# A change to a kernel

A Trainium2 kernel in Tile for eight cores. Each change is traced through the code before it is run; then its result is given, and at the end why.

## The inputs

From the reference program:

~~~python
kernel_name = 'mk_flamingo_gated_d1_seqx_r2_091c78'
~~~

The reference program's inputs, by name, type and shape, before any split over the cores:

~~~text
x: bfloat16 [16, 256, 512]
ctx_1024: bfloat16 [16, 256, 512]
g_xattn: bfloat16 [1]
g_ffn: bfloat16 [1]
L0_xattn_Wq: bfloat16 [512, 512]
L0_xattn_Wk: bfloat16 [512, 512]
L0_xattn_Wv: bfloat16 [512, 512]
L0_xattn_Wo: bfloat16 [512, 512]
L0_xattn_bo: bfloat16 [512]
L0_ffn_router_w: bfloat16 [512, 8]
L0_ffn_w_gate: bfloat16 [8, 512, 256]
L0_ffn_w_up: bfloat16 [8, 512, 256]
L0_ffn_w_down: bfloat16 [8, 256, 512]
L0_ffn_ws_gate: bfloat16 [512, 512]
L0_ffn_ws_up: bfloat16 [512, 512]
L0_ffn_ws_down: bfloat16 [512, 512]
~~~

## The kernel

This version passes the check below.

~~~python
from concourse import mybir, bass
from concourse.masks import make_identity
BF = mybir.dt.bfloat16
F32 = mybir.dt.float32
AF = mybir.ActivationFunctionType
ALU = mybir.AluOpType
AX = mybir.AxisListType
SCALE = float(1.0 / (32.0 ** 0.5))
NEG = -1.0e30
def input_shard_spec():
    cores = ("core_a", "core_b", "hbm")
    return {"x": (cores, None, None), "ctx_1024": (cores, None, None)}
def kernel(tc, ins, outs):
    nc = tc.nc
    x, ctx, out = ins["x"], ins["ctx_1024"], outs[0]
    from contextlib import ExitStack
    with ExitStack() as st:
        sb = st.enter_context(tc.sbuf_pool(name="sb", bufs=1))
        wk = st.enter_context(tc.sbuf_pool(name="wk", bufs=2))
        ps = st.enter_context(tc.psum_pool(name="ps", bufs=1))
        def bank(dtype=F32, shape=None, tag="m", bufs=2, name="m"):
            return ps.tile(shape or [128, 512], dtype, tag=tag, bufs=bufs, name=name)
        every = []
        PE = mybir.EngineType.PE
        warm = sb.tile([128, 512], BF, name="warm")
        nc.vector.memset(warm[:], 0.0)
        half = sb.tile([128, 4], F32, name="half")
        nc.vector.memset(half[:], -0.5)
        tdum = sb.tile([128, 1], F32, name="tdum")
        nc.scalar.activation(out=tdum[:], in_=half[:, 0:1], func=AF.Exp)
        ident = sb.tile([128, 128], BF, name="ident")
        make_identity(nc, ident[:])
        maskU = sb.tile([128, 2, 128], BF, name="maskU")
        nc.gpsimd.memset(maskU[:], 0.0)
        nc.gpsimd.affine_select(
            out=maskU[:], in_=maskU[:], pattern=[[0, 2], [-1, 128]], compare_op=ALU.is_ge,
            fill=NEG, base=0, channel_multiplier=1,
        )
        xs = sb.tile([128, 4, 512], BF, name="xs")
        cs = sb.tile([128, 4, 512], BF, name="cs", tag="cw0")
        cv = ctx.rearrange("b (t p) d -> p (b t) d", p=128)
        xv = x.rearrange("b (t p) d -> p (b t) d", p=128)
        wrawT = {
            "k": sb.tile([128, 8, 512], BF, name="wrawkq", tag="big0"),
            "v": sb.tile([128, 8, 512], BF, name="wrawvo", tag="big1"),
        }
        wTt = {
            "k": sb.tile([128, 8, 512], BF, name="wTkq", tag="big2"),
            "v": sb.tile([128, 8, 512], BF, name="wTvo", tag="big3"),
        }
        def wslot(d, n):
            return d["k" if n in "kq" else "v"][:, 0:4, :] if n in "kv" else d["k" if n in "kq" else "v"][:, 4:8, :]
        wraw = {n: wslot(wrawT, n) for n in "kqvo"}
        wT = {n: wslot(wTt, n) for n in "kqvo"}
        gx = sb.tile([128, 2], BF, name="gx")
        bo = sb.tile([128, 512], BF, name="bo")
        rw = sb.tile([128, 4, 8], BF, name="rw")
        wsg = sb.tile([128, 4, 512], BF, name="wsg")
        wsu = sb.tile([128, 4, 512], BF, name="wsu")
        wsd = sb.tile([128, 4, 512], BF, name="wsd")
        def ldw(eng, n):
            eng.dma_start(out=wraw[n], in_=ins[f"L0_xattn_W{n}"].rearrange("(a p) d -> p a d", p=128))
        nc.sync.dma_start(out=cs[:, 0:2, :], in_=cv[:, 0:2, :])
        nc.scalar.dma_start(out=xs[:, 0:2, :], in_=xv[:, 0:2, :])
        ldw(nc.sync, "k")
        ldw(nc.scalar, "v")
        ldw(nc.sync, "q")
        nc.scalar.dma_start(out=cs[:, 2:4, :], in_=cv[:, 2:4, :])
        nc.sync.dma_start(out=xs[:, 2:4, :], in_=xv[:, 2:4, :])
        nc.gpsimd.dma_start(out=gx[:, 0:1], in_=ins["g_xattn"].rearrange("(a o) -> a o", a=1).broadcast_to([128, 1]))
        nc.gpsimd.dma_start(out=gx[:, 1:2], in_=ins["g_ffn"].rearrange("(a o) -> a o", a=1).broadcast_to([128, 1]))
        nc.gpsimd.dma_start(out=rw[:], in_=ins["L0_ffn_router_w"].rearrange("(a p) e -> p a e", p=128))
        nc.gpsimd.dma_start(out=bo[:], in_=ins["L0_xattn_bo"].rearrange("(a o) -> a o", a=1).broadcast_to([128, 512]))
        ldw(nc.sync, "o")
        nc.sync.dma_start(out=wsg[:], in_=ins["L0_ffn_ws_gate"].rearrange("(a p) f -> p a f", p=128))
        nc.sync.dma_start(out=wsu[:], in_=ins["L0_ffn_ws_up"].rearrange("(a p) f -> p a f", p=128))
        wg, wu, wd = [], [], []
        for e in range(8):
            g = sb.tile([128, 4, 256], BF, name=f"wg{e}")
            u = sb.tile([128, 4, 256], BF, name=f"wu{e}")
            nc.sync.dma_start(out=g[:], in_=ins["L0_ffn_w_gate"][e].rearrange("(a p) f -> p a f", p=128))
            nc.sync.dma_start(out=u[:], in_=ins["L0_ffn_w_up"][e].rearrange("(a p) f -> p a f", p=128))
            wg.append(g)
            wu.append(u)
        nc.sync.dma_start(out=wsd[:], in_=ins["L0_ffn_ws_down"].rearrange("(a p) f -> p a f", p=128))
        for e in range(8):
            d = sb.tile([128, 2, 512], BF, name=f"wd{e}")
            nc.sync.dma_start(out=d[:], in_=ins["L0_ffn_w_down"][e].rearrange("(a p) d -> p a d", p=128))
            wd.append(d)
        def evac(out_ap, in_ap, eng):
            if eng == "a":
                nc.scalar.copy(out=out_ap, in_=in_ap)
            else:
                nc.vector.tensor_copy(out=out_ap, in_=in_ap)
        def layernorm(src, nt, name, dst):
            mv = sb.tile([128, nt, 2], F32, name=f"mv{name}")
            for t in range(nt):
                bs = wk.tile([128, 6], F32, name="bs")
                nc.vector.bn_stats(out=bs[:], in_=src[:, t, :])
                nc.vector.bn_aggr(out=mv[:, t, :], in_=bs[:])
            rs = sb.tile([128, nt], F32, name=f"rs{name}")
            nc.vector.tensor_scalar(out=rs[:], in0=mv[:, :, 1], scalar1=1e-5, scalar2=None, op0=ALU.add)
            nc.gpsimd.tensor_tensor(out=rs[:], in0=rs[:], in1=half[:, 0:nt], op=ALU.pow)
            for t in range(nt):
                nc.vector.tensor_scalar(
                    out=dst[:, t, :], in0=src[:, t, :], scalar1=mv[:, t, 0:1], scalar2=rs[:, t : t + 1],
                    op0=ALU.subtract, op1=ALU.mult,
                )
        def transpose_tok(src, dst, eng, tag="m"):
            pt = bank(BF, [128, 4, 256], tag=tag)
            for kd in range(4):
                for t in range(2):
                    nc.tensor.transpose(pt[:, kd, t * 128 : (t + 1) * 128], src[:, t, kd * 128 : (kd + 1) * 128], ident[:])
            if eng == "b":
                evac(dst[:, 0:2, :], pt[:, 0:2, :], "v")
                evac(dst[:, 2:4, :], pt[:, 2:4, :], "a")
            else:
                evac(dst[:], pt[:], eng)
        def transpose_w(n, tag, eng):
            for half_ in range(2):
                pt = bank(BF, [128, 2, 512], tag=tag)
                for k2 in range(2):
                    kd = half_ * 2 + k2
                    for og in range(4):
                        nc.tensor.transpose(pt[:, k2, og * 128 : (og + 1) * 128], wraw[n][:, og, kd * 128 : (kd + 1) * 128], ident[:])
                evac(wT[n][:, half_ * 2 : half_ * 2 + 2, :], pt[:], eng[half_])
                yield 530
        qT = [sb.tile([128, 4, 256], BF, name=f"qT{b}") for b in range(2)]
        kT = [sb.tile([128, 4, 256], BF, name=f"kT{b}") for b in range(2)]
        cT = [sb.tile([128, 4, 256], BF, name=f"cT{b}") for b in range(2)]
        xT = [sb.tile([128, 4, 256], BF, name=f"xT{b}") for b in range(2)]
        vA = [sb.tile([128, 2, 16, 33], BF, name=f"vA{b}") for b in range(2)]
        xn = sb.tile([128, 4, 512], BF, name="xn", tag="cw1")
        for b in range(2):
            nc.gpsimd.memset(vA[b][:, :, :, 32:33], 1.0)
        def proj_T(n, b, hp, eng, tag="m"):
            src, dst = (cT[b], kT[b]) if n == "k" else (xT[b], qT[b])
            p = bank(F32, [128, 2, 256], tag=tag)
            for o2 in range(2):
                og = hp * 2 + o2
                for kd in range(4):
                    nc.tensor.matmul(
                        p[:, o2, :], lhsT=wT[n][:, kd, og * 128 : (og + 1) * 128], rhs=src[:, kd, :],
                        start=(kd == 0), stop=(kd == 3),
                    )
                if o2 == 0:
                    yield 525
            dv = dst[:, hp * 2 : hp * 2 + 2, :]
            if n == "k":
                evac(dv, p[:], eng)
            elif eng == "a":
                nc.scalar.mul(out=dv, in_=p[:], mul=SCALE)
            else:
                nc.vector.tensor_scalar(out=dv, in0=p[:], scalar1=SCALE, scalar2=None, op0=ALU.mult)
            yield 525
        def proj_v(b, t, eng, tag="m"):
            p = bank(tag=tag)
            for kd in range(4):
                nc.tensor.matmul(
                    p[:], lhsT=cT[b][:, kd, t * 128 : (t + 1) * 128], rhs=wT["v"][:, kd, :],
                    start=(kd == 0), stop=(kd == 3),
                )
                if kd == 1:
                    yield 525
            evac(vA[b][:, t, :, 0:32], p[:].rearrange("p (h d) -> p h d", h=16), eng)
            yield 525
        def run(g):
            for _ in g:
                pass
        ysb = [sb.tile([128, 2, 512], BF, name=f"ysb{b}") for b in range(2)]
        def att_S(u):
            b, og, hf = u["id"]
            rs = (2 * hf, 2 * hf + 1)
            S = ps.tile([128, 2, 512], F32, tag="s", bufs=2, name="s")
            for i, r in enumerate(rs):
                nc.tensor.matmul(
                    S[:, i, :].rearrange("p (a k) -> p a k", a=4)[:, 0:3:2, :], lhsT=ident[:], rhs=maskU[:],
                    start=True, stop=False, skip_group_check=True,
                )
            for i, r in enumerate(rs):
                sl = slice(32 * r, 32 * r + 32)
                nc.tensor.matmul(
                    S[:, i, 0:128], lhsT=qT[b][sl, og, 0:128], rhs=kT[b][sl, og, 0:128],
                    start=False, stop=True, tile_position=(32 * r, 0), skip_group_check=True,
                )
            for i, r in enumerate(rs):
                sl = slice(32 * r, 32 * r + 32)
                nc.tensor.matmul(
                    S[:, i, 128:384], lhsT=qT[b][sl, og, 128:256], rhs=kT[b][sl, og, 0:256],
                    start=False, stop=True, tile_position=(32 * r, 0), skip_group_check=True,
                )
            m = wk.tile([128, 2, 2], F32, name="m", bufs=3)
            nc.vector.tensor_reduce(out=m[:, 0, :], in_=S[:, :, 0:128], axis=AX.X, op=ALU.max, negate=True)
            nc.vector.tensor_reduce(out=m[:, 1, :], in_=S[:, :, 128:384], axis=AX.X, op=ALU.max, negate=True)
            E_ = wk.tile([128, 2, 384], BF, name="E_", bufs=3)
            for i in range(2):
                nc.scalar.activation(out=E_[:, i, 0:128], in_=S[:, i, 0:128], func=AF.Exp, bias=m[:, 0, i : i + 1])
                nc.scalar.activation(out=E_[:, i, 128:384], in_=S[:, i, 128:384], func=AF.Exp, bias=m[:, 1, i : i + 1])
            u["E"] = E_
        def att_T(u, eng):
            pp = bank(BF, [128, 2, 384], tag="a")
            for i in range(2):
                for k3 in range(3):
                    nc.tensor.transpose(pp[:, i, k3 * 128 : (k3 + 1) * 128], u["E"][:, i, k3 * 128 : (k3 + 1) * 128], ident[:])
            u["P"] = wk.tile([128, 2, 384], BF, name="P", bufs=3)
            evac(u["P"][:], pp[:], eng)
        def att_V(u):
            b, og, hf = u["id"]
            P = u["P"]
            Y = bank(F32, [128, 2, 2, 33], tag="a")
            for i in range(2):
                h = og * 4 + 2 * hf + i
                nc.tensor.matmul(Y[:, 0, i, :], lhsT=P[:, i, 0:128], rhs=vA[b][:, 0, h, :], start=True, stop=True)
                nc.tensor.matmul(Y[:, 1, i, :], lhsT=P[:, i, 128:256], rhs=vA[b][:, 0, h, :], start=True, stop=False)
                nc.tensor.matmul(Y[:, 1, i, :], lhsT=P[:, i, 256:384], rhs=vA[b][:, 1, h, :], start=False, stop=True)
            rc = wk.tile([128, 2, 2, 1], F32, name="rc", bufs=3)
            nc.vector.reciprocal(out=rc[:], in_=Y[:, :, :, 32:33])
            nc.vector.tensor_tensor(
                out=ysb[b][:, :, (og * 4 + 2 * hf) * 32 : (og * 4 + 2 * hf + 2) * 32].rearrange("p a (h d) -> p a h d", h=2),
                in0=Y[:, :, :, 0:32], in1=rc[:].broadcast_to([128, 2, 2, 32]), op=ALU.mult,
            )
        tg = sb.tile([128, 2], F32, name="tg")
        xb = sb.tile([128, 4, 512], F32, name="xb")
        tgbo = sb.tile([128, 512], F32, name="tgbo")
        yT = [sb.tile([128, 4, 256], BF, name=f"yT{b}") for b in range(2)]
        x2 = [sb.tile([128, 2, 512], F32, name=f"x2_{b}") for b in range(2)]
        x2n = [sb.tile([128, 2, 512], BF, name=f"x2n{b}") for b in range(2)]
        x2T = [sb.tile([128, 4, 256], BF, name=f"x2T{b}") for b in range(2)]
        wbc = [None, None]
        def post_steps(b, wscale):
            def s0():
                transpose_tok(ysb[b], yT[b], "b")
            def s1(t):
                p = bank()
                for kd in range(4):
                    nc.tensor.matmul(
                        p[:], lhsT=yT[b][:, kd, t * 128 : (t + 1) * 128], rhs=wT["o"][:, kd, :],
                        start=(kd == 0), stop=(kd == 3),
                    )
                nc.vector.scalar_tensor_tensor(
                    out=x2[b][:, t, :], in0=p[:], scalar=tg[:, 0:1], in1=xb[:, 2 * b + t, :], op0=ALU.mult, op1=ALU.add
                )
                if t == 1:
                    layernorm(x2[b], 2, f"f{b}", x2n[b])
            def s2():
                transpose_tok(x2n[b], x2T[b], "b")
            wts = sb.tile([128, 2, 8], BF, name=f"wts{b}")
            def s3():
                lp = bank(F32, [128, 2, 8])
                for t in range(2):
                    for kd in range(4):
                        nc.tensor.matmul(
                            lp[:, t, :], lhsT=x2T[b][:, kd, t * 128 : (t + 1) * 128], rhs=rw[:, kd, :],
                            start=(kd == 0), stop=(kd == 3),
                        )
                lg = sb.tile([128, 2, 8], F32, name=f"lg{b}")
                nc.vector.tensor_copy(out=lg[:], in_=lp[:])
                srt = sb.tile([128, 2, 8], F32, name=f"srt{b}")
                ew = sb.tile([128, 2, 8], F32, name=f"ew{b}")
                sm = sb.tile([128, 2], F32, name=f"sm{b}")
                for t in range(2):
                    nc.vector.max(out=srt[:, t, :], in_=lg[:, t, :])
                nm = sb.tile([128, 2], F32, name=f"nm{b}")
                nc.vector.tensor_scalar(out=nm[:], in0=srt[:, :, 0], scalar1=-1.0, scalar2=None, op0=ALU.mult)
                for t in range(2):
                    nc.scalar.activation(
                        out=ew[:, t, :], in_=lg[:, t, :], func=AF.Exp, bias=nm[:, t : t + 1], accum_out=sm[:, t : t + 1]
                    )
                rsm = sb.tile([128, 2], F32, name=f"rsm{b}")
                nc.vector.reciprocal(out=rsm[:], in_=sm[:])
                for t in range(2):
                    nc.vector.scalar_tensor_tensor(
                        out=ew[:, t, :], in0=lg[:, t, :], scalar=srt[:, t, 5:6], in1=ew[:, t, :], op0=ALU.is_ge, op1=ALU.mult
                    )
                    nc.vector.tensor_scalar(
                        out=wts[:, t, :], in0=ew[:, t, :], scalar1=rsm[:, t : t + 1], scalar2=None, op0=ALU.mult
                    )
                wbc[b] = sb.tile([128, 8, 256], BF, name=f"wbc{b}", tag=f"cw{b}")
            def s4(ep):
                p = bank(F32, [128, 2, 256], tag="a")
                for e2 in range(2):
                    for t in range(2):
                        nc.tensor.matmul(
                            p[:, e2, t * 128 : (t + 1) * 128],
                            lhsT=wts[:, t, ep * 2 + e2 : ep * 2 + e2 + 1].broadcast_to([128, 128]), rhs=ident[:],
                            start=True, stop=True,
                        )
                evac(wbc[b][:, ep * 2 : ep * 2 + 2, :], p[:], "a")
            return s0, s1, s2, s3, s4
        hs = [sb.tile([128, 20, 256], BF, name=f"hs{b}") for b in range(2)]
        def glu(b, k, tanh, own, pool_scale):
            wg_, wu_, f0, dst, e = (wsg, wsu, 256 * k, 2 * k, None) if k < 2 else (wg[k - 2], wu[k - 2], 0, 2 * k, k - 2)
            if own:
                g = bank(F32, [128, 2, 256])[:]
                u = bank(F32, [128, 2, 256])[:]
            else:
                gu = ps.tile([128, 2, 2, 256], F32, tag="s", bufs=2, name="s")
                g, u = gu[:, 0], gu[:, 1]
            for w_, o in ((wg_, g), (wu_, u)):
                for ft in range(2):
                    fs = slice(f0 + ft * 128, f0 + (ft + 1) * 128)
                    for kd in range(4):
                        nc.tensor.matmul(o[:, ft, :], lhsT=w_[:, kd, fs], rhs=x2T[b][:, kd, :], start=(kd == 0), stop=(kd == 3))
                    if not (o is u and ft == 1):
                        yield 525
            s = wk.tile([128, 2, 256], BF, name="s_act", bufs=3)
            if tanh:
                th = wk.tile([128, 2, 256], F32, name="th", bufs=2)
                nc.scalar.activation(out=th[:], in_=g, func=AF.Tanh, scale=0.5)
                nc.vector.scalar_tensor_tensor(out=s[:], in0=th[:], scalar=1.0, in1=g, op0=ALU.add, op1=ALU.mult)
                sc = 0.5
            else:
                nc.scalar.activation(out=s[:], in_=g, func=AF.Silu)
                sc = 1.0
            h = hs[b][:, dst : dst + 2, :] if e is None else wk.tile([128, 2, 256], BF, name="h", bufs=3)[:]
            if tanh:
                nc.vector.scalar_tensor_tensor(out=h, in0=u, scalar=sc, in1=s[:], op0=ALU.mult, op1=ALU.mult)
            else:
                nc.vector.tensor_tensor(out=h, in0=u, in1=s[:], op=ALU.mult)
            if e is not None:
                for ft in range(2):
                    (nc.gpsimd if pool_scale else nc.vector).tensor_tensor(
                        out=hs[b][:, dst + ft, :], in0=h[:, ft, :], in1=wbc[b][:, e, :], op=ALU.mult
                    )
            yield 525
        oc = [sb.tile([128, 512], BF, name=f"oc{i}") for i in range(4)]
        def down(b, t, cols=(0, 512)):
            c0, c1 = cols
            p = bank(F32, [128, c1 - c0])
            ts_ = slice(t * 128, (t + 1) * 128)
            for j in range(20):
                rhs = wsd[:, j, c0:c1] if j < 4 else wd[(j - 4) // 2][:, (j - 4) % 2, c0:c1]
                nc.tensor.matmul(p[:], lhsT=hs[b][:, j, ts_], rhs=rhs, start=(j == 0), stop=(j == 19))
                if j % 2 == 1 and j < 19:
                    yield 525
            nc.vector.scalar_tensor_tensor(
                out=oc[2 * b + t][:, c0:c1], in0=p[:], scalar=tg[:, 1:2], in1=x2[b][:, t, c0:c1], op0=ALU.mult, op1=ALU.add
            )
            yield 525
        def chain(*gs):
            for g in gs:
                yield from g
        def call(f, *a):
            f(*a)
            yield 500
        def pump(g, ns):
            while ns > 0:
                got = next(g, None)
                if got is None:
                    return
                ns -= got
        mctx = tc.manual_schedule(engines={PE})
        mctx.__enter__()
        wps = bank()
        for _ in range(9):
            nc.tensor.matmul(wps[:], lhsT=warm[:, 0:128], rhs=warm[:], start=True, stop=True)
        transpose_tok(cs[:, 0:2, :], cT[0], "b")
        run(transpose_w("k", "a", "va"))
        layernorm(xs[:, 0:2, :], 2, "1a", xn[:, 0:2, :])
        run(proj_T("k", 0, 0, "a"))
        run(transpose_w("v", "a", "va"))
        run(proj_T("k", 0, 1, "a"))
        transpose_tok(xn[:, 0:2, :], xT[0], "b")
        run(transpose_w("q", "a", "va"))
        run(proj_v(0, 0, "a"))
        run(proj_T("q", 0, 0, "a"))
        nc.scalar.activation(out=tg[:], in_=gx[:], func=AF.Tanh)
        layernorm(xs[:, 2:4, :], 2, "1b", xn[:, 2:4, :])
        nc.gpsimd.tensor_scalar(out=tgbo[:], in0=bo[:], scalar1=tg[:, 0:1], scalar2=None, op0=ALU.mult)
        for t in range(4):
            nc.gpsimd.tensor_tensor(out=xb[:, t, :], in0=xs[:, t, :], in1=tgbo[:], op=ALU.add)
        units = [{"id": (b, og, hf)} for b in range(2) for og in range(4) for hf in range(2)]
        fill = chain(
            proj_v(0, 1, "a"), proj_T("q", 0, 1, "a"),
            call(transpose_tok, cs[:, 2:4, :], cT[1], "b"), proj_T("k", 1, 0, "a"),
            call(transpose_tok, xn[:, 2:4, :], xT[1], "b"), proj_T("q", 1, 0, "a"),
            proj_v(1, 0, "a"), proj_v(1, 1, "a"), transpose_w("o", "m", "va"),
        )
        fill2 = chain(proj_T("k", 1, 1, "a"), proj_T("q", 1, 1, "a"))
        p0 = post_steps(0, 0.5)
        p1 = post_steps(1, 1.0)
        att_S(units[0])
        pump(fill, 600)
        att_S(units[1])
        pump(fill, 1500)
        moe0 = chain(*[glu(0, k, k < 6, k < 5, True) for k in range(10)])
        for i in range(16):
            att_T(units[i], "v" if i % 2 else "a")
            if i + 2 < 16:
                if i + 2 == 8:
                    run(fill)
                att_S(units[i + 2])
            if i < 7:
                pump(fill, 600)
            elif i == 8:
                p0[0]()
            elif i == 9:
                p0[1](0)
                p0[1](1)
            elif i == 13:
                p0[2]()
                pump(moe0, 500)
                p0[3]()
            elif i >= 14:
                pump(moe0, 700)
            if i == 7 or i == 8 or i == 10:
                pump(fill2, 1050)
            att_V(units[i])
            if i < 7:
                pump(fill, 600)
            elif i >= 13:
                pump(moe0, 1000)
            if i == 15:
                p0[4](0)
                p0[4](1)
                p0[4](2)
                p0[4](3)
        pump(moe0, 1050)
        p1[0]()
        pump(moe0, 1050)
        p1[1](0)
        p1[1](1)
        pump(moe0, 4200)
        p1[2]()
        pump(moe0, 1050)
        p1[3]()
        pump(moe0, 3000)
        for ep in range(4):
            p1[4](ep)
            pump(moe0, 500)
        run(moe0)
        moe1 = chain(*[glu(1, k, False, False, False) for k in range(10)])
        pump(moe1, 4200)
        run(down(0, 0))
        run(down(0, 1))
        run(moe1)
        run(down(1, 0))
        run(down(1, 1))
        mctx.__exit__(None, None, None)
        ov = out.rearrange("(r b) (t p) d -> b t p r d", b=2, t=2)
        for c in range(4):
            every.append(sb.tile([128, 8, 512], BF, name=f"ev{c}", tag=f"big{c}"))
        for c in range(4):
            with tc.collective(replica_groups=[list(range(8))], shared_outs=[every[c][:]], sems=1) as cc:
                inc = cc.remote_dma_broadcast_einops(
                    every[c][:], oc[c][:], remote_sem=cc.sems[0], repeat="R p f -> S p R f"
                )
                cc.wait_inc(cc.sems[0], inc, acquire=[every[c][:]])
            nc.sync.dma_start(out=ov[c // 2, c % 2], in_=every[c][:])
~~~

## The check

Each version is built for the chip and then run in the instruction-level simulator with its race detector on. The run must end, and the outputs must be finite and agree with the reference within bounds. A version can fail by a data race, a semaphore race, a deadlock, NaN or inf, wrong values, a read of memory that it has not written, or a refusal by the build. The simulator fills memory that was never written with NaN and refuses most reads of bytes that still belong to an earlier tile. Tile gives a tile its slot at its first write; tiles of one tag take their slots in the order in which the code first writes them, while other ready work may be reordered; a deadlock over slots is found when the kernel is built.

## Change 1, to the kernel above

~~~diff
--- before.py
+++ after.py
@@ -58,20 +58,22 @@
         wsg = sb.tile([128, 4, 512], BF, name="wsg")
         wsu = sb.tile([128, 4, 512], BF, name="wsu")
         wsd = sb.tile([128, 4, 512], BF, name="wsd")
-        def ldw(eng, n):
-            eng.dma_start(out=wraw[n], in_=ins[f"L0_xattn_W{n}"].rearrange("(a p) d -> p a d", p=128))
+        def ldw(eng, n, o0, o1):
+            wv_ = ins[f"L0_xattn_W{n}"].rearrange("(a p) d -> p a d", p=128)
+            eng.dma_start(out=wraw[n][:, o0:o1, :], in_=wv_[:, o0:o1, :])
+        nc.scalar.dma_start(out=xs[:, 0:2, :], in_=xv[:, 0:2, :])
         nc.sync.dma_start(out=cs[:, 0:2, :], in_=cv[:, 0:2, :])
-        nc.scalar.dma_start(out=xs[:, 0:2, :], in_=xv[:, 0:2, :])
-        ldw(nc.sync, "k")
-        ldw(nc.scalar, "v")
-        ldw(nc.sync, "q")
-        nc.scalar.dma_start(out=cs[:, 2:4, :], in_=cv[:, 2:4, :])
+        for o0, o1 in ((0, 2), (2, 4)):
+            ldw(nc.sync, "k", o0, o1)
+            ldw(nc.sync, "q", o0, o1)
+            ldw(nc.sync, "v", o0, o1)
+        nc.sync.dma_start(out=cs[:, 2:4, :], in_=cv[:, 2:4, :])
         nc.sync.dma_start(out=xs[:, 2:4, :], in_=xv[:, 2:4, :])
         nc.gpsimd.dma_start(out=gx[:, 0:1], in_=ins["g_xattn"].rearrange("(a o) -> a o", a=1).broadcast_to([128, 1]))
         nc.gpsimd.dma_start(out=gx[:, 1:2], in_=ins["g_ffn"].rearrange("(a o) -> a o", a=1).broadcast_to([128, 1]))
         nc.gpsimd.dma_start(out=rw[:], in_=ins["L0_ffn_router_w"].rearrange("(a p) e -> p a e", p=128))
         nc.gpsimd.dma_start(out=bo[:], in_=ins["L0_xattn_bo"].rearrange("(a o) -> a o", a=1).broadcast_to([128, 512]))
-        ldw(nc.sync, "o")
+        ldw(nc.sync, "o", 0, 4)
         nc.sync.dma_start(out=wsg[:], in_=ins["L0_ffn_ws_gate"].rearrange("(a p) f -> p a f", p=128))
         nc.sync.dma_start(out=wsu[:], in_=ins["L0_ffn_ws_up"].rearrange("(a p) f -> p a f", p=128))
         wg, wu, wd = [], [], []
@@ -92,7 +94,7 @@
                 nc.scalar.copy(out=out_ap, in_=in_ap)
             else:
                 nc.vector.tensor_copy(out=out_ap, in_=in_ap)
-        def layernorm(src, nt, name, dst):
+        def ln_stats(src, nt, name):
             mv = sb.tile([128, nt, 2], F32, name=f"mv{name}")
             for t in range(nt):
                 bs = wk.tile([128, 6], F32, name="bs")
@@ -101,6 +103,9 @@
             rs = sb.tile([128, nt], F32, name=f"rs{name}")
             nc.vector.tensor_scalar(out=rs[:], in0=mv[:, :, 1], scalar1=1e-5, scalar2=None, op0=ALU.add)
             nc.gpsimd.tensor_tensor(out=rs[:], in0=rs[:], in1=half[:, 0:nt], op=ALU.pow)
+            return mv, rs
+        def ln_norm(src, nt, st_, dst):
+            mv, rs = st_
             for t in range(nt):
                 nc.vector.tensor_scalar(
                     out=dst[:, t, :], in0=src[:, t, :], scalar1=mv[:, t, 0:1], scalar2=rs[:, t : t + 1],
@@ -116,15 +121,20 @@
                 evac(dst[:, 2:4, :], pt[:, 2:4, :], "a")
             else:
                 evac(dst[:], pt[:], eng)
-        def transpose_w(n, tag, eng):
-            for half_ in range(2):
-                pt = bank(BF, [128, 2, 512], tag=tag)
-                for k2 in range(2):
-                    kd = half_ * 2 + k2
-                    for og in range(4):
-                        nc.tensor.transpose(pt[:, k2, og * 128 : (og + 1) * 128], wraw[n][:, og, kd * 128 : (kd + 1) * 128], ident[:])
-                evac(wT[n][:, half_ * 2 : half_ * 2 + 2, :], pt[:], eng[half_])
-                yield 530
+        def transpose_w(n, half_, tag, eng):
+            pt = bank(BF, [128, 4, 256], tag=tag)
+            for kd in range(4):
+                for o in range(2):
+                    nc.tensor.transpose(
+                        pt[:, kd, o * 128 : (o + 1) * 128], wraw[n][:, 2 * half_ + o, kd * 128 : (kd + 1) * 128], ident[:]
+                    )
+            dst = wT[n][:, :, half_ * 256 : (half_ + 1) * 256]
+            if eng == "b":
+                evac(dst[:, 0:2, :], pt[:, 0:2, :], "v")
+                evac(dst[:, 2:4, :], pt[:, 2:4, :], "a")
+            else:
+                evac(dst, pt[:], eng)
+            yield 530
         qT = [sb.tile([128, 4, 256], BF, name=f"qT{b}") for b in range(2)]
         kT = [sb.tile([128, 4, 256], BF, name=f"kT{b}") for b in range(2)]
         cT = [sb.tile([128, 4, 256], BF, name=f"cT{b}") for b in range(2)]
@@ -153,17 +163,17 @@
             else:
                 nc.vector.tensor_scalar(out=dv, in0=p[:], scalar1=SCALE, scalar2=None, op0=ALU.mult)
             yield 525
-        def proj_v(b, t, eng, tag="m"):
-            p = bank(tag=tag)
+        def proj_v(b, t, eng, tag="m", h0=0, nh=16):
+            p = bank(F32, [128, nh * 32], tag=tag)
             for kd in range(4):
                 nc.tensor.matmul(
-                    p[:], lhsT=cT[b][:, kd, t * 128 : (t + 1) * 128], rhs=wT["v"][:, kd, :],
+                    p[:], lhsT=cT[b][:, kd, t * 128 : (t + 1) * 128], rhs=wT["v"][:, kd, h0 * 32 : (h0 + nh) * 32],
                     start=(kd == 0), stop=(kd == 3),
                 )
                 if kd == 1:
-                    yield 525
-            evac(vA[b][:, t, :, 0:32], p[:].rearrange("p (h d) -> p h d", h=16), eng)
-            yield 525
+                    yield 33 * nh
+            evac(vA[b][:, t, h0 : h0 + nh, 0:32], p[:].rearrange("p (h d) -> p h d", h=nh), eng)
+            yield 33 * nh
         def run(g):
             for _ in g:
                 pass
@@ -227,11 +237,12 @@
         x2n = [sb.tile([128, 2, 512], BF, name=f"x2n{b}") for b in range(2)]
         x2T = [sb.tile([128, 4, 256], BF, name=f"x2T{b}") for b in range(2)]
         wbc = [None, None]
-        def post_steps(b, wscale):
+        def post_steps(b):
+            keep = {}
             def s0():
-                transpose_tok(ysb[b], yT[b], "b")
+                transpose_tok(ysb[b], yT[b], "b", tag="ma"[b])
             def s1(t):
-                p = bank()
+                p = bank(tag="ma"[b])
                 for kd in range(4):
                     nc.tensor.matmul(
                         p[:], lhsT=yT[b][:, kd, t * 128 : (t + 1) * 128], rhs=wT["o"][:, kd, :],
@@ -241,12 +252,14 @@
                     out=x2[b][:, t, :], in0=p[:], scalar=tg[:, 0:1], in1=xb[:, 2 * b + t, :], op0=ALU.mult, op1=ALU.add
                 )
                 if t == 1:
-                    layernorm(x2[b], 2, f"f{b}", x2n[b])
+                    keep["ln"] = ln_stats(x2[b], 2, f"f{b}")
+            def s1b():
+                ln_norm(x2[b], 2, keep["ln"], x2n[b])
             def s2():
-                transpose_tok(x2n[b], x2T[b], "b")
+                transpose_tok(x2n[b], x2T[b], "b", tag="ma"[b])
             wts = sb.tile([128, 2, 8], BF, name=f"wts{b}")
             def s3():
-                lp = bank(F32, [128, 2, 8])
+                lp = bank(F32, [128, 2, 8], tag="a")
                 for t in range(2):
                     for kd in range(4):
                         nc.tensor.matmul(
@@ -266,6 +279,9 @@
                     nc.scalar.activation(
                         out=ew[:, t, :], in_=lg[:, t, :], func=AF.Exp, bias=nm[:, t : t + 1], accum_out=sm[:, t : t + 1]
                     )
+                keep.update(lg=lg, srt=srt, ew=ew, sm=sm)
+            def s3b():
+                lg, srt, ew, sm = keep["lg"], keep["srt"], keep["ew"], keep["sm"]
                 rsm = sb.tile([128, 2], F32, name=f"rsm{b}")
                 nc.vector.reciprocal(out=rsm[:], in_=sm[:])
                 for t in range(2):
@@ -285,8 +301,8 @@
                             lhsT=wts[:, t, ep * 2 + e2 : ep * 2 + e2 + 1].broadcast_to([128, 128]), rhs=ident[:],
                             start=True, stop=True,
                         )
-                evac(wbc[b][:, ep * 2 : ep * 2 + 2, :], p[:], "a")
-            return s0, s1, s2, s3, s4
+                evac(wbc[b][:, ep * 2 : ep * 2 + 2, :], p[:], "va"[ep % 2])
+            return s0, s1, s1b, s2, s3, s3b, s4
         hs = [sb.tile([128, 20, 256], BF, name=f"hs{b}") for b in range(2)]
         def glu(b, k, tanh, own, pool_scale):
             wg_, wu_, f0, dst, e = (wsg, wsu, 256 * k, 2 * k, None) if k < 2 else (wg[k - 2], wu[k - 2], 0, 2 * k, k - 2)
@@ -296,22 +312,26 @@
             else:
                 gu = ps.tile([128, 2, 2, 256], F32, tag="s", bufs=2, name="s")
                 g, u = gu[:, 0], gu[:, 1]
-            for w_, o in ((wg_, g), (wu_, u)):
-                for ft in range(2):
-                    fs = slice(f0 + ft * 128, f0 + (ft + 1) * 128)
-                    for kd in range(4):
-                        nc.tensor.matmul(o[:, ft, :], lhsT=w_[:, kd, fs], rhs=x2T[b][:, kd, :], start=(kd == 0), stop=(kd == 3))
-                    if not (o is u and ft == 1):
-                        yield 525
+            def mm(w_, o, ft):
+                fs = slice(f0 + ft * 128, f0 + (ft + 1) * 128)
+                for kd in range(4):
+                    nc.tensor.matmul(o[:, ft, :], lhsT=w_[:, kd, fs], rhs=x2T[b][:, kd, :], start=(kd == 0), stop=(kd == 3))
+            mm(wg_, g, 0)
+            yield 525
+            mm(wg_, g, 1)
             s = wk.tile([128, 2, 256], BF, name="s_act", bufs=3)
             if tanh:
                 th = wk.tile([128, 2, 256], F32, name="th", bufs=2)
                 nc.scalar.activation(out=th[:], in_=g, func=AF.Tanh, scale=0.5)
+            else:
+                nc.scalar.activation(out=s[:], in_=g, func=AF.Silu)
+            yield 525
+            mm(wu_, u, 0)
+            yield 525
+            mm(wu_, u, 1)
+            if tanh:
                 nc.vector.scalar_tensor_tensor(out=s[:], in0=th[:], scalar=1.0, in1=g, op0=ALU.add, op1=ALU.mult)
-                sc = 0.5
-            else:
-                nc.scalar.activation(out=s[:], in_=g, func=AF.Silu)
-                sc = 1.0
+            sc = 0.5
             h = hs[b][:, dst : dst + 2, :] if e is None else wk.tile([128, 2, 256], BF, name="h", bufs=3)[:]
             if tanh:
                 nc.vector.scalar_tensor_tensor(out=h, in0=u, scalar=sc, in1=s[:], op0=ALU.mult, op1=ALU.mult)
@@ -349,84 +369,102 @@
                 if got is None:
                     return
                 ns -= got
-        mctx = tc.manual_schedule(engines={PE})
+        mctx = tc.manual_schedule(engines={PE, mybir.EngineType.DVE, mybir.EngineType.Activation})
         mctx.__enter__()
-        wps = bank()
-        for _ in range(9):
+        wps = bank(tag="a")
+        for _ in range(6):
             nc.tensor.matmul(wps[:], lhsT=warm[:, 0:128], rhs=warm[:], start=True, stop=True)
-        transpose_tok(cs[:, 0:2, :], cT[0], "b")
-        run(transpose_w("k", "a", "va"))
-        layernorm(xs[:, 0:2, :], 2, "1a", xn[:, 0:2, :])
+        ln0 = ln_stats(xs[:, 0:2, :], 2, "1a")
+        transpose_tok(cs[:, 0:2, :], cT[0], "a")
+        run(transpose_w("k", 0, "m", "v"))
+        ln_norm(xs[:, 0:2, :], 2, ln0, xn[:, 0:2, :])
+        run(transpose_w("q", 0, "a", "a"))
         run(proj_T("k", 0, 0, "a"))
-        run(transpose_w("v", "a", "va"))
-        run(proj_T("k", 0, 1, "a"))
+        run(transpose_w("v", 0, "a", "v"))
         transpose_tok(xn[:, 0:2, :], xT[0], "b")
-        run(transpose_w("q", "a", "va"))
-        run(proj_v(0, 0, "a"))
+        run(proj_v(0, 0, "v", h0=0, nh=8))
         run(proj_T("q", 0, 0, "a"))
-        nc.scalar.activation(out=tg[:], in_=gx[:], func=AF.Tanh)
-        layernorm(xs[:, 2:4, :], 2, "1b", xn[:, 2:4, :])
-        nc.gpsimd.tensor_scalar(out=tgbo[:], in0=bo[:], scalar1=tg[:, 0:1], scalar2=None, op0=ALU.mult)
-        for t in range(4):
-            nc.gpsimd.tensor_tensor(out=xb[:, t, :], in0=xs[:, t, :], in1=tgbo[:], op=ALU.add)
+        run(transpose_w("k", 1, "m", "v"))
         units = [{"id": (b, og, hf)} for b in range(2) for og in range(4) for hf in range(2)]
+        def tg_step():
+            nc.scalar.activation(out=tg[:], in_=gx[:], func=AF.Tanh)
+            nc.gpsimd.tensor_scalar(out=tgbo[:], in0=bo[:], scalar1=tg[:, 0:1], scalar2=None, op0=ALU.mult)
+            for t in range(4):
+                nc.gpsimd.tensor_tensor(out=xb[:, t, :], in0=xs[:, t, :], in1=tgbo[:], op=ALU.add)
+            return ln_stats(xs[:, 2:4, :], 2, "1b")
+        att_S(units[0])
+        run(proj_v(0, 1, "v", h0=0, nh=8))
+        run(proj_T("k", 0, 1, "v"))
+        att_S(units[1])
+        run(transpose_w("q", 1, "m", "a"))
+        ln1 = tg_step()
+        run(proj_T("q", 0, 1, "v"))
         fill = chain(
-            proj_v(0, 1, "a"), proj_T("q", 0, 1, "a"),
-            call(transpose_tok, cs[:, 2:4, :], cT[1], "b"), proj_T("k", 1, 0, "a"),
+            transpose_w("v", 1, "m", "v"), proj_v(0, 0, "a", h0=8, nh=8), proj_v(0, 1, "v", h0=8, nh=8),
+            call(transpose_tok, cs[:, 2:4, :], cT[1], "b"), proj_T("k", 1, 0, "v"),
             call(transpose_tok, xn[:, 2:4, :], xT[1], "b"), proj_T("q", 1, 0, "a"),
-            proj_v(1, 0, "a"), proj_v(1, 1, "a"), transpose_w("o", "m", "va"),
+            proj_v(1, 0, "v"), proj_v(1, 1, "a"), transpose_w("o", 0, "m", "v"), transpose_w("o", 1, "m", "a"),
         )
-        fill2 = chain(proj_T("k", 1, 1, "a"), proj_T("q", 1, 1, "a"))
-        p0 = post_steps(0, 0.5)
-        p1 = post_steps(1, 1.0)
-        att_S(units[0])
-        pump(fill, 600)
-        att_S(units[1])
-        pump(fill, 1500)
-        moe0 = chain(*[glu(0, k, k < 6, k < 5, True) for k in range(10)])
-        for i in range(16):
-            att_T(units[i], "v" if i % 2 else "a")
+        fill2 = chain(proj_T("k", 1, 1, "v"), proj_T("q", 1, 1, "v"))
+        p0 = post_steps(0)
+        p1 = post_steps(1)
+        moe0 = chain(*[glu(0, k, k < 7, k < 4, True) for k in range(10)])
+        for i in range(17):
+            if i < 16:
+                att_T(units[i], "v" if i % 2 else "a")
+            if i == 1:
+                ln_norm(xs[:, 2:4, :], 2, ln1, xn[:, 2:4, :])
             if i + 2 < 16:
                 if i + 2 == 8:
                     run(fill)
+                if i + 2 == 12:
+                    run(fill2)
                 att_S(units[i + 2])
             if i < 7:
-                pump(fill, 600)
-            elif i == 8:
+                pump(fill, 700)
+            elif i == 9:
                 p0[0]()
-            elif i == 9:
+                pump(fill2, 1050)
+            elif i == 10:
                 p0[1](0)
                 p0[1](1)
-            elif i == 13:
+            elif i == 11:
                 p0[2]()
-                pump(moe0, 500)
+            elif i == 12:
                 p0[3]()
-            elif i >= 14:
-                pump(moe0, 700)
-            if i == 7 or i == 8 or i == 10:
-                pump(fill2, 1050)
-            att_V(units[i])
-            if i < 7:
-                pump(fill, 600)
             elif i >= 13:
                 pump(moe0, 1000)
-            if i == 15:
-                p0[4](0)
-                p0[4](1)
-                p0[4](2)
-                p0[4](3)
+            if i == 7 or i == 8:
+                pump(fill2, 1050)
+            if i > 0:
+                att_V(units[i - 1])
+            if i < 7:
+                pump(fill, 700)
+            elif i == 13:
+                p0[4]()
+            elif i == 14:
+                p0[5]()
+                pump(moe0, 500)
+            elif i >= 15:
+                pump(moe0, 1000)
+                p0[6](2 * (i - 15))
+                p0[6](2 * (i - 15) + 1)
         pump(moe0, 1050)
         p1[0]()
         pump(moe0, 1050)
         p1[1](0)
         p1[1](1)
-        pump(moe0, 4200)
+        pump(moe0, 3150)
         p1[2]()
         pump(moe0, 1050)
         p1[3]()
-        pump(moe0, 3000)
+        pump(moe0, 1050)
+        p1[4]()
+        pump(moe0, 1050)
+        p1[5]()
+        pump(moe0, 1050)
         for ep in range(4):
-            p1[4](ep)
+            p1[6](ep)
             pump(moe0, 500)
         run(moe0)
         moe1 = chain(*[glu(1, k, False, False, False) for k in range(10)])
~~~

### Trace

1. Hunks in order.
 - Loads: `ldw` takes a row-block range; k, q and v load in halves `(0,2)` and `(2,4)`, all on sync.
 - `layernorm` splits into `ln_stats` (returns `mv, rs`) and `ln_norm`.
 - `transpose_w(n, half_, tag, eng)` handles two row blocks over all four kd, into `pt` [128,4,256].
 - `proj_v` gains `h0`, `nh`.
 - `post_steps` returns seven functions, with PSUM tags `"ma"[b]` and "a".
 - `glu` issues its activation between the g and u matmuls, and `sc` is always 0.5.
 - `manual_schedule` covers PE, DVE and Activation.
 - The prologue, unit loop and tail are reordered, with `att_V` one trip late.

2. Loads. `wraw[n][:, o0:o1, :]` receives W rows `a*128+p` for a in o0..o1-1. Halves (0,2) and (2,4) cover a = 0..3, and `ldw(nc.sync, "o", 0, 4)` covers o. Both xs halves and both cs halves are still loaded. No byte that was loaded before is now left unloaded.

3. Weight transpose. Is the layout unchanged? The old code put the transpose of `wraw[:, og, kd block]` at `wT[:, kd, og*128..]`. The new one puts block `2*half_+o` at `pt[:, kd, o*128..]`, then copies to `wT[n][:, :, half_*256:(half_+1)*256]`. For half_=1, o=0 that is block 2 at columns 256..383, as before. `pt` holds 4·256·2 = 2048 bytes, one bank. Transposed runs are 128 two-byte elements, even and word-aligned, the form for which the Trainium skill's PSUM page says each element lands at its own address. Shapes [128,4,256] agree on both sides.

4. First reads in the prologue.
 - `proj_T("k",0,0)` needs columns 0..255 of `wT["k"]` and `cT[0]`; `transpose_w("k",0,"m","v")` and `transpose_tok(cs..., cT[0], "a")` precede it.
 - `proj_T("q",0,0)` follows `transpose_w("q",0)`, `ln_norm` of xn 0:2 and the xT[0] transpose.
 - `proj_v(0,0,h0=0,nh=8)` reads `wT["v"]` columns 0..255, from `transpose_w("v",0)`.
 - `att_S(units[0])` and `att_S(units[1])` use og 0, present.
 - Row groups og 2,3 of batch 0 come from `proj_T("k",0,1)` and `proj_T("q",0,1)`, after the half-1 transposes of k and q and before the loop. Units 4..7 first use them at i=2.

5. `proj_v` shape: p is [128, 256] for nh=8, rearranged with h=8 to [128,8,32], and the target `vA[b][:, t, 0:8, 0:32]` matches. The ones column was memset on GpSimd earlier.

6. Do the fill pumps produce v heads 8..15 and batch 1 in time? Fill yields are 530; 264×4; 500; 525×2; 500; 525×2; 528×4; 530×2.
 - i=0: the first pump of 700 takes 530+264, the second takes 264×3. All of v for batch 0 is done; heads 8..15 are first read by `att_V(units[4])` at i=5.
 - i=1: `ln_norm(xs[:, 2:4, :]...)` is issued before the pumps, which take 500+525, then 525+500. The last 500 is the xT[1] transpose, after its xn is written.
 - i=2: q for batch 1 (525+525), then `proj_v(1,0)`. i=3: `proj_v(1,1)`, then both halves of o.
 - `att_S(units[8])` at i=6 has its og 0 inputs. `fill2` has four yields of 525, taken at i=7 and i=8, before `att_S(units[12])` at i=10.

7. The delayed `att_V`. At trip i, P_i is written by `att_T` before `att_V(units[i-1])` reads P_{i-1}; two are live against `bufs=3`. E_ of units i+1 and i+2 are live, also under 3. At i=16 `att_T` is guarded and `att_V(units[15])` runs. `p0[0]()` at i=9 reads ysb[0], whose last unit 7 was done at i=8. `p1[0]()` follows the loop.

8. Step indices: 0=s0, 1=s1, 2=s1b, 3=s2, 4=s3, 5=s3b, 6=s4. The calls at i=9..16 use them in that order, and the tail does the same for p1. `keep` is filled in s1 for t==1 before s1b, and in s3 before s3b. No stale index is found.

9. Can a glu reach `wbc[0]` while it is None or unwritten? Each glu yields four times, and its scaling runs just before the fourth. moe0 starts at i=13, after s2 at i=12 wrote x2T[0]. Counts: i=13: 2; i=14: 2+1=5; i=15: 2+2=9, then s4(0), s4(1) write experts 0..3; i=16: 11, then 13, then experts 4..7. The first wbc read is glu k=2, yield 12, at i=16, expert 0, already written. Expert 4 is read at yield 28, later still. For batch 1, moe1 is created after all `p1[6](ep)`.

10. Slots under in-order PE, DVE and ACT. PSUM is m 2 + a 2 + s 2×2 = 8 banks. An own glu (k<4) holds both m slots while suspended. Does anything else first-write "m" meanwhile? From i=13, p0 uses only "a" (s3, s4), p1 uses `"ma"[1]` = "a", fill and fill2 are exhausted, and `down` comes after `run(moe0)`. Every "a" tile but the warm-up's `wps`, which is never read, is written and drained within one function. glu k≥4 takes "s", whose last attention writer was `att_S(units[15])` at i=13. So each slot wait is met by instructions earlier in code order, and that order is a feasible schedule.

11. SBUF tag reuse. wbc[0] on cw0 needs cs dead: its last read is the cT[1] transpose at i=1. wbc[1] on cw1 needs xn dead: last read also at i=1. big0..big3 are reused after `s1` of batch 1 last read `wT["o"]`. Tile sizes and buffer counts do not grow.

12. glu arithmetic. tanh branch: s = (tanh(g/2)+1)·g, h = 0.5·u·s = silu(g)·u. Silu branch: `tensor_tensor` of u and s, no factor. ACT reads g while PE writes u: g and u are separate banks, both with own and in `gu[:, 0]`, `gu[:, 1]` (2 KiB each). `mm(wg_, g, 1)` clears only bits in g's bank after ft=0 is complete, so data stays.

13. Engine legality. GpSimd keeps SBUF operands only (`tgbo`, `xb`, `h`, `rs`). Each DVE multiply in `glu` has at most u or g in PSUM. The "b" copies put DVE and ACT in one bank, a collision case per the skill's PSUM page, but Tile serializes a same-bank pair of two engines within a tensor.

14. Weighing. The riskiest new access is glu k=2's read of `wbc[0][:, 0, :]`, closed by `p0[6](2 * (i - 15))` at i=15, before yield 12. Next is the two-slot "m" hold, closed by `tag="ma"[b]` and `tag="a"` in s3. What remains is the behaviour of `manual_schedule` on three engines, which the printed lines do not show failing. The forecast is that the version will pass.

Verdict before the run: it passes the check (chance of passing: 86 in 100).

### Result

The version passed the check.

## Why change 1 passed

A near version deadlocked:

~~~text
concourse.bass_interp.DeadlockException: Deadlock detected!
Tile m_1239 (needed by I-1240, InstMatmult from kernel.py::118) is waiting for a slot of tag 'm' (without tag= or offset=, a tile's tag is its name) of pool 'ps' (bufs=2); all of that tag's slots are held by m_1210, m_1211.
If the tiles on a line above must be live at the same time, raise bufs= for their tag or give some of them another tag.
Core 0, ins I-1241, InstMatmult from kernel.py::118 deadlocked waiting for instruction I-1240, InstMatmult from kernel.py::118 to start in instruction I-1241
[cut]
~~~

From that version to this one:

~~~diff
--- before.py
+++ after.py
@@ -241,7 +241,7 @@
             keep = {}
             def s0():
-                transpose_tok(ysb[b], yT[b], "b")
+                transpose_tok(ysb[b], yT[b], "b", tag="ma"[b])
             def s1(t):
-                p = bank()
+                p = bank(tag="ma"[b])
                 for kd in range(4):
                     nc.tensor.matmul(
@@ -257,8 +257,8 @@
                 ln_norm(x2[b], 2, keep["ln"], x2n[b])
             def s2():
-                transpose_tok(x2n[b], x2T[b], "b")
+                transpose_tok(x2n[b], x2T[b], "b", tag="ma"[b])
             wts = sb.tile([128, 2, 8], BF, name=f"wts{b}")
             def s3():
-                lp = bank(F32, [128, 2, 8])
+                lp = bank(F32, [128, 2, 8], tag="a")
                 for t in range(2):
                     for kd in range(4):
~~~

The easiest break was the PSUM tag "m" (two slots) while `glu` is suspended. Trips 13 to 16 pump moe0 to 2, 5, 9 and 13 yields, and `pump(moe0, 1050)` makes 15. Glu 3 is an own glu (`k < 4`, yields 13 to 16), so at `p1[0]()` g and the first half of u have been written, and each holds a slot.

Neither slot can free first. u still needs `mm(wu_, u, 1)`, later on PE. g's last reader is the DVE `scalar_tensor_tensor` with `in1=g`. It is issued after `p1[0]()`'s DVE copy, and `manual_schedule` now fixes DVE order as well as PE order.

Here `transpose_tok(ysb[b], yT[b], "b", tag="ma"[b])` takes "a" for batch 1. The near version took "m". Its message, that m_1239 waits while m_1210 and m_1211 hold all of that tag's slots, fits this: by the hunk header `+121`, line 118 is the `nc.tensor.transpose` of `transpose_tok`, so I-1240 is the transpose, and by the counts above the two holders are glu 3's g and u. The rule follows from the fixed orders: a slot waited for cannot be freed by work that the fixed orders put behind the waiting instruction, or behind work that depends on it.

In the kernel before the change the default "m" stood too. Its `p1[0]()` came at 13 yields, with u unwritten. `p1[1](0)` came at 15, but only PE was fixed, so ACT and DVE could likely finish reading g and free it.

On a chip. No chip run of this version is shown, and a pass in the simulator leaves that open.

The trace in hindsight. The forecast was right. Step 10 decided it: p1 on "a" keeps away from the "m" slots that a suspended glu holds. One overstatement there: "holds both m slots while suspended". u is first written after the second yield, so g alone is held at yields 1 and 2, and both from the third. The trace did not place `p1[0]()` at yield 15, nor say that fixing DVE order keeps g's slot held. The counts in steps 6 and 9 recount as written. The result settles step 14's doubt about `manual_schedule` on three engines for this order.

To carry over. When a change fixes another engine's order, or moves work into a suspended generator, count its yields at each interleaved call. Check that any slot of a shared PSUM tag needed there is freed by instructions earlier in every fixed order.
